# Deeper staging of the three-way bf16 split in the latent projection phase: one `val`/`rest` slot per job, with matching semaphore credits

A Trainium2 kernel in raw Bass, reviewed for correctness before it was run.

## The reference

~~~python
import numpy as np
import jax
import jax.numpy as jnp
def _softmax(x, axis=-1):
    return jax.nn.softmax(x, axis=axis)
def _gelu(x):
    return jax.nn.gelu(x, approximate=True)
def _silu(x):
    return jax.nn.silu(x)
def _sigmoid(x):
    return jax.nn.sigmoid(x)
def _layernorm(x, axis=-1, eps=1e-05):
    m = jnp.mean(x, axis=axis, keepdims=True)
    v = jnp.var(x, axis=axis, keepdims=True)
    return (x - m) / jnp.sqrt(v + eps)
def _scatter_add(tgt, idx, src, axis=0):
    return tgt.at[idx].add(src)
def _segment_sum(src, seg, n):
    return jax.ops.segment_sum(src, seg, n)
kernel_name = 'mk_sandwich_d2_jaxref_r8_be8f3e'
def setup_inputs(seed: int=0):
    np.random.seed(seed)
    _w = jnp.asarray
    def _L0_attn_setup():
        import jax, jax.numpy as jnp
        import numpy as np
        B, T, D, H = (1, 512, 128, 16)
        DK = D // H
        SCALE = 1.0 / float(np.sqrt(DK))
        NEG = -1000000000.0
        key = jax.random.key(seed)
        k1, k2, k3 = jax.random.split(key, 3)
        x = jax.random.normal(k1, (B, T, D), dtype=jnp.float32)
        Wqkv = jax.random.normal(k2, (3 * D, D), dtype=jnp.float32) * 0.02
        Wout = jax.random.normal(k3, (D, D), dtype=jnp.float32) * 0.02
        return {'x': x, 'Wqkv': Wqkv, 'Wout': Wout}
    _L0_attn_in = _L0_attn_setup()
    def _L0_ffn_setup():
        import jax, jax.numpy as jnp
        import numpy as np
        B, T, C = (2, 256, 128)
        H, D = (16, 64)
        CR = 8
        R = C // CR
        ROPE = D // 2
        NOPE = D - ROPE
        E, K, I, S = (8, 2, 64, 1)
        THETA = 100000.0
        EPS = 1e-05
        def _rmsnorm(x, w):
            rms = jnp.sqrt(jnp.mean(x * x, axis=-1, keepdims=True) + EPS)
            return w * (x / rms)
        def _rope(xh):
            d = xh.shape[-1]
            t = jnp.arange(xh.shape[2], dtype=jnp.float32)
            freqs = 1.0 / THETA ** (jnp.arange(0, d, 2, dtype=jnp.float32) / d)
            ang = jnp.outer(t, freqs)
            cos, sin = (jnp.cos(ang), jnp.sin(ang))
            xr = xh.reshape(xh.shape[:-1] + (d // 2, 2))
            x0, x1 = (xr[..., 0], xr[..., 1])
            rot = jnp.stack([x0 * cos - x1 * sin, x0 * sin + x1 * cos], axis=-1)
            return rot.reshape(xh.shape)
        def _attention(x, Wq, Wkva, Wkvb, Wo):
            b, t, _ = x.shape
            q = (x @ Wq).reshape(b, t, H, D).transpose(0, 2, 1, 3)
            ckv = x @ Wkva
            kv_latent, k_rope = (ckv[:, :, :R], ckv[:, :, R:])
            kv = (kv_latent @ Wkvb).reshape(b, t, H, NOPE).transpose(0, 2, 1, 3)
            k_rope = jnp.broadcast_to(k_rope[:, None, :, :], (b, H, t, ROPE))
            q_nope, q_rope = (q[..., :NOPE], q[..., NOPE:])
            q = jnp.concatenate([q_nope, _rope(q_rope)], axis=-1)
            k = jnp.concatenate([kv, _rope(k_rope)], axis=-1)
            v = jnp.concatenate([kv, jnp.zeros_like(k_rope)], axis=-1)
            att = jnp.einsum('bhqd,bhkd->bhqk', q, k) / jnp.sqrt(jnp.float32(D))
            mask = jnp.tril(jnp.ones((t, t), dtype=bool))
            att = jnp.where(mask, att, jnp.float32(-jnp.inf))
            att = jax.nn.softmax(att, axis=-1)
            y = jnp.einsum('bhqk,bhkd->bhqd', att, v)
            y = y.transpose(0, 2, 1, 3).reshape(b, t, H * D)
            return y @ Wo
        def _experts(x_flat, Wg, Wu, Wd):
            g = jax.nn.silu(jnp.einsum('nc,eci->nei', x_flat, Wg))
            u = jnp.einsum('nc,eci->nei', x_flat, Wu)
            return jnp.einsum('nei,eic->nec', g * u, Wd)
        def _moe(x, Wgate, expert_bias, Wg, Wu, Wd, sWg, sWu, sWd):
            b, t, c = x.shape
            xf = x.reshape(-1, c)
            shared = jnp.mean(_experts(xf, sWg, sWu, sWd), axis=1)
            logits = xf @ Wgate + expert_bias
            probs = jax.nn.softmax(logits, axis=-1)
            topk_p, topk_i = jax.lax.top_k(probs, K)
            topk_p = topk_p / jnp.sum(topk_p, axis=-1, keepdims=True)
            comb = jnp.sum(jax.nn.one_hot(topk_i, E, dtype=xf.dtype) * topk_p[..., None], axis=1)
            routed = jnp.einsum('ne,nec->nc', comb, _experts(xf, Wg, Wu, Wd))
            return (shared + routed).reshape(b, t, c)
        key = jax.random.key(seed)
        ks = jax.random.split(key, 16)
        w = lambda k, shp: jax.random.normal(k, shp, dtype=jnp.float32) * 0.02
        return {'x': jax.random.normal(ks[0], (B, T, C), dtype=jnp.float32), 'w_ln1': jnp.ones((C,), jnp.float32), 'Wq': w(ks[1], (C, H * D)), 'Wkva': w(ks[2], (C, R + ROPE)), 'Wkvb': w(ks[3], (R, H * NOPE)), 'Wo': w(ks[4], (H * D, C)), 'w_ln2': jnp.ones((C,), jnp.float32), 'Wgate': w(ks[5], (C, E)), 'expert_bias': jnp.zeros((E,), jnp.float32), 'Wg': w(ks[6], (E, C, I)), 'Wu': w(ks[7], (E, C, I)), 'Wd': w(ks[8], (E, I, C)), 'sWg': w(ks[9], (S, C, I)), 'sWu': w(ks[10], (S, C, I)), 'sWd': w(ks[11], (S, I, C))}
    _L0_ffn_in = _L0_ffn_setup()
    def _L1_attn_setup():
        import jax, jax.numpy as jnp
        import numpy as np
        N_HEAD = 16
        key = jax.random.key(seed)
        k1, k2 = jax.random.split(key)
        B, T, C = (4, 256, 128)
        x = jax.random.normal(k1, (B, T, C), dtype=jnp.float32)
        w_qkv = jax.random.normal(k2, (C, 3 * C), dtype=jnp.float32) * (1.0 / np.sqrt(C))
        return {'x': x, 'w_qkv': w_qkv}
    _L1_attn_in = _L1_attn_setup()
    def _L1_ffn_setup():
        import jax, jax.numpy as jnp
        import numpy as np
        D_MODEL, D_FF, RANK = (128, 512, 32)
        B, S = (4, 512)
        key = jax.random.key(seed)
        ks = jax.random.split(key, 7)
        return {'x': jax.random.normal(ks[0], (B, S, D_MODEL), dtype=jnp.float32), 'U1': jax.random.normal(ks[1], (D_MODEL, RANK), dtype=jnp.float32) * 0.02, 'V1': jax.random.normal(ks[2], (RANK, D_FF), dtype=jnp.float32) * 0.02, 'b1': jnp.zeros((D_FF,), dtype=jnp.float32), 'U2': jax.random.normal(ks[3], (D_FF, RANK), dtype=jnp.float32) * 0.02, 'V2': jax.random.normal(ks[4], (RANK, D_MODEL), dtype=jnp.float32) * 0.02, 'b2': jnp.zeros((D_MODEL,), dtype=jnp.float32)}
    _L1_ffn_in = _L1_ffn_setup()
    _d = {'L0_attn_x': _L0_attn_in['x'], 'L0_attn_Wqkv': _L0_attn_in['Wqkv'], 'L0_attn_Wout': _L0_attn_in['Wout'], 'L0_ffn_w_ln1': _L0_ffn_in['w_ln1'], 'L0_ffn_Wq': _L0_ffn_in['Wq'], 'L0_ffn_Wkva': _L0_ffn_in['Wkva'], 'L0_ffn_Wkvb': _L0_ffn_in['Wkvb'], 'L0_ffn_Wo': _L0_ffn_in['Wo'], 'L0_ffn_w_ln2': _L0_ffn_in['w_ln2'], 'L0_ffn_Wgate': _L0_ffn_in['Wgate'], 'L0_ffn_expert_bias': _L0_ffn_in['expert_bias'], 'L0_ffn_Wg': _L0_ffn_in['Wg'], 'L0_ffn_Wu': _L0_ffn_in['Wu'], 'L0_ffn_Wd': _L0_ffn_in['Wd'], 'L0_ffn_sWg': _L0_ffn_in['sWg'], 'L0_ffn_sWu': _L0_ffn_in['sWu'], 'L0_ffn_sWd': _L0_ffn_in['sWd'], 'L1_attn_w_qkv': _L1_attn_in['w_qkv'], 'L1_ffn_U1': _L1_ffn_in['U1'], 'L1_ffn_V1': _L1_ffn_in['V1'], 'L1_ffn_b1': _L1_ffn_in['b1'], 'L1_ffn_U2': _L1_ffn_in['U2'], 'L1_ffn_V2': _L1_ffn_in['V2'], 'L1_ffn_b2': _L1_ffn_in['b2']}
    _x0 = _d['L0_attn_x']
    _d['L0_attn_x'] = jax.random.normal(jax.random.fold_in(jax.random.key(seed), 1), (4, 1024, 128), dtype=_x0.dtype)
    del _x0
    return _d
def reference(L0_attn_x, L0_attn_Wqkv, L0_attn_Wout, L0_ffn_w_ln1, L0_ffn_Wq, L0_ffn_Wkva, L0_ffn_Wkvb, L0_ffn_Wo, L0_ffn_w_ln2, L0_ffn_Wgate, L0_ffn_expert_bias, L0_ffn_Wg, L0_ffn_Wu, L0_ffn_Wd, L0_ffn_sWg, L0_ffn_sWu, L0_ffn_sWd, L1_attn_w_qkv, L1_ffn_U1, L1_ffn_V1, L1_ffn_b1, L1_ffn_U2, L1_ffn_V2, L1_ffn_b2):
    def _L0_attn_ref(x, Wqkv, Wout):
        import jax, jax.numpy as jnp
        import numpy as np
        B, T, D, H = (1, 512, 128, 16)
        DK = D // H
        SCALE = 1.0 / float(np.sqrt(DK))
        NEG = -1000000000.0
        b, t, d = x.shape
        qkv = jnp.einsum('btd,ed->bte', x, Wqkv)
        qkv = qkv.reshape(b, t, 3, H, DK).transpose(2, 0, 3, 1, 4)
        q, k, v = (qkv[0], qkv[1], qkv[2])
        scores = jnp.einsum('bhtd,bhsd->bhts', q, k) * SCALE
        scores = jnp.clip(scores, -10.0, 10.0)
        mask = jnp.triu(jnp.full((t, t), NEG, dtype=scores.dtype), k=1)
        scores = scores + mask[None, None, :, :]
        attn = jax.nn.softmax(scores, axis=-1)
        out = jnp.einsum('bhts,bhsd->bhtd', attn, v)
        out = out.transpose(0, 2, 1, 3).reshape(b, t, d)
        return jnp.einsum('btd,ed->bte', out, Wout)
    def _L0_ffn_ref(x, w_ln1, Wq, Wkva, Wkvb, Wo, w_ln2, Wgate, expert_bias, Wg, Wu, Wd, sWg, sWu, sWd):
        import jax, jax.numpy as jnp
        import numpy as np
        B, T, C = (2, 256, 128)
        H, D = (16, 64)
        CR = 8
        R = C // CR
        ROPE = D // 2
        NOPE = D - ROPE
        E, K, I, S = (8, 2, 64, 1)
        THETA = 100000.0
        EPS = 1e-05
        def _rmsnorm(x, w):
            rms = jnp.sqrt(jnp.mean(x * x, axis=-1, keepdims=True) + EPS)
            return w * (x / rms)
        def _rope(xh):
            d = xh.shape[-1]
            t = jnp.arange(xh.shape[2], dtype=jnp.float32)
            freqs = 1.0 / THETA ** (jnp.arange(0, d, 2, dtype=jnp.float32) / d)
            ang = jnp.outer(t, freqs)
            cos, sin = (jnp.cos(ang), jnp.sin(ang))
            xr = xh.reshape(xh.shape[:-1] + (d // 2, 2))
            x0, x1 = (xr[..., 0], xr[..., 1])
            rot = jnp.stack([x0 * cos - x1 * sin, x0 * sin + x1 * cos], axis=-1)
            return rot.reshape(xh.shape)
        def _attention(x, Wq, Wkva, Wkvb, Wo):
            b, t, _ = x.shape
            q = (x @ Wq).reshape(b, t, H, D).transpose(0, 2, 1, 3)
            ckv = x @ Wkva
            kv_latent, k_rope = (ckv[:, :, :R], ckv[:, :, R:])
            kv = (kv_latent @ Wkvb).reshape(b, t, H, NOPE).transpose(0, 2, 1, 3)
            k_rope = jnp.broadcast_to(k_rope[:, None, :, :], (b, H, t, ROPE))
            q_nope, q_rope = (q[..., :NOPE], q[..., NOPE:])
            q = jnp.concatenate([q_nope, _rope(q_rope)], axis=-1)
            k = jnp.concatenate([kv, _rope(k_rope)], axis=-1)
            v = jnp.concatenate([kv, jnp.zeros_like(k_rope)], axis=-1)
            att = jnp.einsum('bhqd,bhkd->bhqk', q, k) / jnp.sqrt(jnp.float32(D))
            mask = jnp.tril(jnp.ones((t, t), dtype=bool))
            att = jnp.where(mask, att, jnp.float32(-jnp.inf))
            att = jax.nn.softmax(att, axis=-1)
            y = jnp.einsum('bhqk,bhkd->bhqd', att, v)
            y = y.transpose(0, 2, 1, 3).reshape(b, t, H * D)
            return y @ Wo
        def _experts(x_flat, Wg, Wu, Wd):
            g = jax.nn.silu(jnp.einsum('nc,eci->nei', x_flat, Wg))
            u = jnp.einsum('nc,eci->nei', x_flat, Wu)
            return jnp.einsum('nei,eic->nec', g * u, Wd)
        def _moe(x, Wgate, expert_bias, Wg, Wu, Wd, sWg, sWu, sWd):
            b, t, c = x.shape
            xf = x.reshape(-1, c)
            shared = jnp.mean(_experts(xf, sWg, sWu, sWd), axis=1)
            logits = xf @ Wgate + expert_bias
            probs = jax.nn.softmax(logits, axis=-1)
            topk_p, topk_i = jax.lax.top_k(probs, K)
            topk_p = topk_p / jnp.sum(topk_p, axis=-1, keepdims=True)
            comb = jnp.sum(jax.nn.one_hot(topk_i, E, dtype=xf.dtype) * topk_p[..., None], axis=1)
            routed = jnp.einsum('ne,nec->nc', comb, _experts(xf, Wg, Wu, Wd))
            return (shared + routed).reshape(b, t, c)
        x = x + _attention(_rmsnorm(x, w_ln1), Wq, Wkva, Wkvb, Wo)
        residual = x
        xn = _rmsnorm(x, w_ln2)
        x_out = _moe(xn, Wgate, expert_bias, Wg, Wu, Wd, sWg, sWu, sWd)
        return residual + x_out
    def _L1_attn_ref(x, w_qkv):
        import jax, jax.numpy as jnp
        import numpy as np
        N_HEAD = 16
        B, T, C = x.shape
        H = N_HEAD
        D = C // H
        qkv = x @ w_qkv
        q, k, v = jnp.split(qkv, 3, axis=2)
        q = q.reshape(B, T, H, D).transpose(0, 2, 1, 3)
        k = k.reshape(B, T, H, D).transpose(0, 2, 1, 3)
        v = v.reshape(B, T, H, D).transpose(0, 2, 1, 3)
        scale = np.float32(1.0 / np.sqrt(D))
        att = jnp.einsum('bhqd,bhkd->bhqk', q, k) * scale
        causal = jnp.tril(jnp.ones((T, T), dtype=bool))
        att = jnp.where(causal, att, -jnp.inf)
        att = jax.nn.softmax(att, axis=-1)
        out = jnp.einsum('bhqk,bhkd->bhqd', att, v)
        return out.transpose(0, 2, 1, 3).reshape(B, T, C)
    def _L1_ffn_ref(x, U1, V1, b1, U2, V2, b2):
        import jax, jax.numpy as jnp
        import numpy as np
        D_MODEL, D_FF, RANK = (128, 512, 32)
        B, S = (4, 512)
        P = jnp.einsum('bsd,dr->bsr', x, U1)
        H = jax.nn.gelu(jnp.einsum('bsr,rf->bsf', P, V1) + b1)
        Q = jnp.einsum('bsf,fr->bsr', H, U2)
        return jnp.einsum('bsr,rd->bsd', Q, V2) + b2
    x = L0_attn_x
    x = x + _layernorm(_L0_attn_ref(_layernorm(x, axis=-1), L0_attn_Wqkv, L0_attn_Wout), axis=-1)
    x = x + _layernorm(_L0_ffn_ref(_layernorm(x, axis=-1), L0_ffn_w_ln1, L0_ffn_Wq, L0_ffn_Wkva, L0_ffn_Wkvb, L0_ffn_Wo, L0_ffn_w_ln2, L0_ffn_Wgate, L0_ffn_expert_bias, L0_ffn_Wg, L0_ffn_Wu, L0_ffn_Wd, L0_ffn_sWg, L0_ffn_sWu, L0_ffn_sWd), axis=-1)
    x = x + _layernorm(_L1_attn_ref(_layernorm(x, axis=-1), L1_attn_w_qkv), axis=-1)
    x = x + _layernorm(_L1_ffn_ref(_layernorm(x, axis=-1), L1_ffn_U1, L1_ffn_V1, L1_ffn_b1, L1_ffn_U2, L1_ffn_V2, L1_ffn_b2), axis=-1)
    return x
_drawn_inputs = setup_inputs
def setup_inputs(seed=0):
    import zlib
    import numpy as np
    out = dict(_drawn_inputs(seed))
    spreads = {'L0_ffn_w_ln1': (1.0, 0.6),
     'L0_ffn_w_ln2': (1.0, 0.6),
     'L0_ffn_expert_bias': (0.0, 0.8),
     'L1_ffn_b1': (0.0, 0.8),
     'L1_ffn_b2': (0.0, 0.331)}
    factors = {'L0_ffn_Wq': 8.0,
     'L0_ffn_Wkva': 8.0,
     'L0_ffn_Wkvb': 8.0,
     'L0_ffn_Wo': 8.0,
     'L0_ffn_Wgate': 8.0,
     'L0_ffn_Wg': 8.0,
     'L0_ffn_Wu': 8.0,
     'L0_ffn_Wd': 8.0,
     'L0_ffn_sWg': 8.0,
     'L0_ffn_sWu': 8.0,
     'L0_ffn_sWd': 8.0,
     'L1_ffn_U1': 8.0,
     'L1_ffn_V1': 8.0,
     'L1_ffn_U2': 5.726,
     'L1_ffn_V2': 6.014}
    for name, (base, spread) in spreads.items():
        noise = np.random.default_rng([zlib.crc32(name.encode()), seed]).standard_normal(out[name].shape)
        drawn = base * np.exp(spread * noise) if base else spread * noise
        out[name] = jnp.asarray(drawn.astype(out[name].dtype))
    for name, factor in factors.items():
        out[name] = (out[name] * factor).astype(out[name].dtype)
    return out
~~~

## The kernel before

This version passed the check below.

Parts that the change does not touch are left out, as marked.

~~~python
from contextlib import ExitStack
import concourse.bass as bass
from concourse import mybir
import numpy as np
P = 128
F32 = mybir.dt.float32
BF16 = mybir.dt.bfloat16
ALU = mybir.AluOpType
ACT = mybir.ActivationFunctionType
AX_X = mybir.AxisListType.X
BATCH, T, C = 4, 1024, 128
TOK = BATCH * T
TILES = TOK // P
CH = 512
CT = CH // P
HALVES = T // CH
KB = T // P
HEADS, QUAD = 16, 4
NQ = HEADS // QUAD
ITEMS = BATCH * NQ
UNIT = CH
ROWS_P = (KB * (KB + 1) // 2) * P // UNIT
UNITS = ROWS_P * QUAD
VW = 32
EPS = 1e-5
BASE = 1
NEG = -1e30
QTERM = (0, 0, 0, 1, 1, 2)
KTERM = (0, 1, 2, 0, 1, 0)
LAT, ROPE, MD = 16, 32, 48
EXPERTS, TOPK, INNER = 8, 2, 64
PAIRS = EXPERTS // 2
RANK, DFF = 32, 512
# ... lines 34 to 64 left out
S_UNITS = key_major_units()
M_UNITS = query_major_units()
def build(nc, ins, consts, out):
    stack = ExitStack()
    with stack:
        def sb(name, shape, dt=F32):
            return stack.enter_context(nc.sbuf_tensor(name, shape, dt))
        phase_sems = []
        def sem(name):
            phase_sems.append(nc.alloc_semaphore(name=name))
# ... lines 75 to 80 left out
        def scratch(name, shape, dt=F32):
            return nc.dram_tensor(name, shape, dt, kind="Internal").ap()
# ... lines 83 to 103 left out
        FOLDED = ("wq_nope", "wkvb_z", "wo_nope")
        TABLES = ("cos_q", "sin_q", "cos_k", "sin_k")
# ... lines 106 to 108 left out
        ps = stack.enter_context(nc.psum_tensor("ps", [P, 8, UNIT], F32))
        pmax = sb("pmax", [P, QUAD, KB, 2])
        mx_sb = sb("mx_sb", [P, 2, QUAD * KB])
        MR = QUAD * KB
# ... lines 113 to 118 left out
        NB = 4
# ... lines 120 to 124 left out
        area_at = [0]
        def work(*shape, dt=F32, parts=P):
            n = int(np.prod(shape))
            words = n if dt == F32 else (n + 1) // 2
# ... lines 129 to 145 left out
        with nc.Block() as block:
# ... lines 147 to 153 left out
            def _(pool):
                nc.gpsimd.memset(zero_f[:, :], 0.0).then_inc(c_zero, 1)
                nc.gpsimd.memset(minus_half[:, :], -0.5).then_inc(c_const, 1)
                pool.wait_ge(c_zero, 1 + BASE)
                nc.gpsimd.affine_select(out=identity[:, :], in_=zero_f[:, :], compare_op=ALU.not_equal, fill=1.0,
                                        base=0, pattern=[[-1, P]], channel_multiplier=1).then_inc(c_const, 1)
                pool.wait_ge(c_const, 2 + BASE)
                nc.gpsimd.tensor_copy(ident_bf[:, :], identity[:, :]).then_inc(c_const, 1)
                nc.gpsimd.affine_select(out=zero_f[:, :], in_=zero_f[:, :], compare_op=ALU.is_ge, fill=NEG,
                                        base=0, pattern=[[-1, P]], channel_multiplier=1).then_inc(c_const, 1)
                pool.wait_ge(c_const, 4 + BASE)
                nc.gpsimd.tensor_copy(causal_bf[:, :], zero_f[:, :]).then_inc(c_bf, 1)
            @block.tensor
            def _(pe):
# ... lines 168 to 193 left out
        class Norm:
# ... lines 195 to 213 left out
            def inverse(self, pool, b, u):
                wait_alone(pool, self.s_mv, 2 * b + u + 1, (self.s_out, 2 * b))
                nc.gpsimd.tensor_scalar(self.ve[:, u, :], self.mv[:, u, :, 1], EPS, None, ALU.add).then_inc(self.s_ve, 1)
                pool.wait_ge(self.s_ve, 2 * b + u + 1 + BASE)
                nc.gpsimd.tensor_tensor(self.rstd[:, u, :], self.ve[:, u, :], minus_half[:, :], ALU.pow)\
                    .then_inc(self.s_rstd, 1)
            def apply(self, dve, b, u, src, dst):
# ... lines 221 to 225 left out
        class RootMean:
# ... lines 227 to 244 left out
            def inverse(self, pool, b, u):
                wait_alone(pool, self.s_ms, 2 * b + u + 1, (self.s_out, 2 * b))
                nc.gpsimd.tensor_scalar(self.ve[:, u, :], self.ms[:, u, :], EPS, None, ALU.add).then_inc(self.s_ve, 1)
                pool.wait_ge(self.s_ve, 2 * b + u + 1 + BASE)
                nc.gpsimd.tensor_tensor(self.rinv[:, u, :], self.ve[:, u, :], minus_half[:, :], ALU.pow)\
                    .then_inc(self.s_rinv, 1)
            def apply(self, act, b, u, src, dst, dst_free):
                wait_alone(act, self.s_rinv, 2 * b + u + 1, dst_free)
                for t in range(CT):
                    i = nc.scalar.activation(dst[:, t, :], src[:, t, :], ACT.Copy, scale=self.rinv[:, u, t:t + 1])
                i.then_inc(self.s_out, 1)
        def transpose_chunk(bank, src):
# ... lines 257 to 259 left out
        def project_heads8(name, wq, wk, wv):
# ... lines 261 to 263 left out
            xnT = work(2, CH)
            rest = work(2, 2, CH)
            parts = work(2, 2, 3, CH, dt=BF16)
            v_pad = work(2, CT, HEADS, VW)
            s_pad = sem(name + "_pad")
# ... lines 269 to 272 left out
            s_p1 = sem(name + "_p1")
            s_r1 = sem(name + "_r1")
            s_p2 = sem(name + "_p2")
            s_p3 = sem(name + "_p3")
            s_vp = sem(name + "_vp")
            s_st = [sem(name + f"_st{u}") for u in range(2)]
            with nc.Block() as block:
                @block.vector
                def _(dve):
# ... lines 282 to 284 left out
                    with dve.Fori(0, BATCH) as b:
# ... lines 286 to 290 left out
                        for u in range(2):
                            dve.wait_ge(s_p3, 4 * b + BASE)
                            for s in range(2):
                                dve.wait_ge(s_p1, 4 * b + 2 * u + s + 1 + BASE)
                                nc.vector.tensor_tensor(rest[:, u, s, :], ps[:, 2 + 2 * s + u, :],
                                                        parts[:, u, s, 0, :], ALU.subtract).then_inc(s_r1, 1)
                            dve.wait_ge(s_v, 2 * b + u + 1 + BASE)
                            dve.wait_ge(s_st[u], 16 * 7 * b + BASE)
                            nc.vector.tensor_copy(v_pad[:, u, :, :, 0:8],
                                                  ps[:, 6 + u, :].rearrange("p (t h d) -> p t h d", t=CT, h=HEADS))\
                                .then_inc(s_vp, 1)
                @block.gpsimd
                def _(pool):
                    with pool.Fori(0, BATCH) as b:
                        for u in range(2):
                            norm.inverse(pool, b, u)
                        for u in range(2):
                            for s in range(2):
                                pool.wait_ge(s_p2, 4 * b + 2 * u + s + 1 + BASE)
                                nc.gpsimd.tensor_tensor(parts[:, u, s, 2, :], rest[:, u, s, :], parts[:, u, s, 1, :],
                                                        ALU.subtract).then_inc(s_p3, 1)
                @block.tensor
                def _(pe):
                    with pe.Fori(0, BATCH) as b:
# ... lines 315 to 318 left out
                        for u in range(2):
                            pe.wait_ge(s_xT, 2 * b + u + 1 + BASE)
                            pe.wait_ge(s_r1, 4 * b + BASE)
                            for s, w in enumerate((wq, wk)):
                                nc.tensor.matmul(ps[:, 2 + 2 * s + u, :], w, xnT[:, u, :], start=True, stop=True)\
# ... lines 324 to 330 left out
                def _(act):
                    with act.Fori(0, BATCH) as b:
                        for u in range(2):
                            act.wait_ge(s_T, 2 * b + u + 1 + BASE)
                            act.wait_ge(s_v, 2 * b + BASE)
                            nc.scalar.activation(xnT[:, u, :], ps[:, u, :], ACT.Copy).then_inc(s_xT, 1)
                        for u in range(2):
                            act.wait_ge(s_st[u], 16 * 7 * b + BASE)
                            for s in range(2):
                                act.wait_ge(s_qk, 4 * b + 2 * u + s + 1 + BASE)
                                nc.scalar.activation(parts[:, u, s, 0, :], ps[:, 2 + 2 * s + u, :], ACT.Copy)\
                                    .then_inc(s_p1, 1)
                            for s in range(2):
                                act.wait_ge(s_r1, 4 * b + 2 * u + s + 1 + BASE)
                                nc.scalar.activation(parts[:, u, s, 1, :], rest[:, u, s, :], ACT.Copy)\
                                    .then_inc(s_p2, 1)
                @block.sync
                def _(sp):
                    sp.wait_ge(s_pad, 2 + BASE)
                    with sp.Fori(0, BATCH) as b:
                        for u in range(2):
                            sp.wait_ge(s_vp, 2 * b + u + 1 + BASE)
                            sp.dma_start(
                                v8_d[bass.ds(b * T + u * CH, CH), :].rearrange("(t p) w -> p t w", p=P),
                                v_pad[:, u, :, :, :].rearrange("p t h w -> p t (h w)")).then_inc(s_st[u], 16)
                            sp.wait_ge(s_p3, 4 * b + 2 * u + 2 + BASE)
                            for s, d in enumerate((q8_d, k8_d)):
                                for part in range(3):
                                    sp.dma_start(
                                        d[bass.ds(b * NQ, NQ), :, part, :, :, u * CH:(u + 1) * CH]
                                        .rearrange("n a d h t -> n a (d h) t"),
                                        parts[:, u, s, part, :]).then_inc(s_st[u], 16)
                    for u in range(2):
                        sp.wait_ge(s_st[u], 16 * 7 * BATCH + BASE)
        def attention(name, scale, latent, has_max, clip):
            S_BANKS, M_BANKS = (4, 2) if has_max else (6, 0)
            LEAD = 12
            o_bank, s_bank0, m_bank0 = 0, 2, 6
            PRING = 3
# ... lines 370 to 405 left out
            DIAGS = diags_before[-1]
# ... lines 407 to 414 left out
            def uses(b, i, off=0):
                return b + (i + off) // NB + 1
            def run_items(eng, item, first=None, rest=None):
                if first is not None:
                    first()
# ... lines 420 to 423 left out
                for i in range(1, NQ):
                    item(BATCH - 1, i, (BATCH - 1) * NQ + i)
                if rest is not None:
                    rest()
            def count_of(eng, b, i):
                if isinstance(b, int):
# ... lines 430 to 433 left out
            with nc.Block() as block:
# ... lines 435 to 530 left out
                def _(pe):
# ... lines 532 to 593 left out
                    def first():
                        pe.sem_inc(s_pv, PRING)
                        if has_max:
                            if not latent:
# ... lines 598 to 623 left out
                def _(act):
                    def item(b, i, last):
                        n = b * NQ + i
                        for t in range(UNITS):
# ... lines 628 to 631 left out
                            nc.scalar.activation(pr_buf[:, (g % PRING) * QUAD + j, :],
                                                 ps[:, s_bank0 + t % S_BANKS, :], ACT.Exp, scale=scale)\
                                .then_inc(s_e, 1)
                    run_items(act, item, lambda: act.sem_inc(s_e, S_BANKS))
                @block.gpsimd
                def _(pool):
                    def item(b, i, last):
                        n = b * NQ + i
                        for t in range(UNITS):
                            g, j = divmod(t, QUAD)
                            for k, q0, nq, off in diag[g]:
# ... lines 643 to 646 left out
                                blk = pr_buf[:, (g % PRING) * QUAD + j, off * P:(off + 1) * P]
                                nc.gpsimd.affine_select(out=blk, in_=blk, compare_op=ALU.is_ge, fill=0.0, base=0,
                                                        pattern=[[1, P]], channel_multiplier=-1).then_inc(s_sel, 1)
                    if has_max and not latent:
                        nc.gpsimd.memset(minus_one, -1.0).then_inc(s_one, 1)
                    if not latent:
                        clear(pool, (2, 3), s_clear[1])
                    run_items(pool, item)
                @block.vector
                def _(dve):
# ... lines 657 to 691 left out
                    def first():
                        if not latent:
                            clear(dve, (0, 1), s_clear[0])
                        if has_max:
                            dve.sem_inc(s_mr, M_BANKS)
                            nc.vector.memset(pmax[:, :, :, :], -3.0e38).then_inc(s_pi, 1)
                            if latent:
# ... lines 699 to 727 left out
        def finish_heads8(name, wo):
# ... lines 729 to 745 left out
            with nc.Block() as block:
# ... lines 747 to 755 left out
                def _(pe):
                    pe.sem_inc(s_rd, 0) if False else None
                    with pe.Fori(0, BATCH) as b:
                        for u in range(2):
# ... lines 760 to 779 left out
                def _(act):
                    if wo is not None:
                        with act.Fori(0, BATCH) as b:
                            for u in range(2):
                                act.wait_ge(s_T2, 2 * b + u + 1 + BASE)
                                act.wait_ge(s_y, 2 * b + BASE)
                                nc.scalar.activation(onT[:, u, :], ps[:, 2 + u, :], ACT.Copy).then_inc(s_c2, 1)
                            for u in range(2):
                                act.wait_ge(s_y, 2 * b + u + 1 + BASE)
                                act.wait_ge(s_res, 2 * b + BASE)
                                nc.scalar.activation(y[:, u, :, :].rearrange("p a b -> p (a b)"), ps[:, 4 + u, :],
                                                     ACT.Copy).then_inc(s_yc, 1)
                @block.gpsimd
                def _(pool):
                    with pool.Fori(0, BATCH) as b:
# ... lines 795 to 797 left out
                def _(dve):
                    dve.sem_inc(s_on, 2)
                    with dve.Fori(0, BATCH) as b:
                        for u in range(2):
# ... lines 802 to 809 left out
                                dve.wait_ge(s_rd, 8 * b + 4 * u + t + 1 + BASE)
                                nc.vector.tensor_tensor(
                                    on[:, u, t, :].rearrange("p (h d) -> p h d", d=8), o3[:, :, 0:8],
                                    rden[:, u, t, :].unsqueeze(2).to_broadcast([P, HEADS, 8]), ALU.mult)\
                                    .then_inc(s_on, 1)
                        for u in range(2):
                            if wo is not None:
                                dve.wait_ge(s_yc, 2 * b + u + 1 + BASE)
                            else:
                                dve.wait_ge(s_on, 8 * b + 4 * u + 4 + 2 + BASE)
                            norm.stats(dve, b, u, (y if wo is not None else on)[:, u, :, :])
                        for u in range(2):
                            src = (y if wo is not None else on)[:, u, :, :]
                            norm.apply(dve, b, u, src, src)
                            dve.wait_ge(norm.s_out, 2 * b + u + 1 + BASE)
                            nc.vector.tensor_tensor(tiles_of(x_res, b, u), tiles_of(x_res, b, u), src, ALU.add)\
                                .then_inc(s_res, 1)
        def project_latent():
            name = "pl"
            area_at[0] = 0
            norm = Norm(name + "ln")
            rms = RootMean(name + "rm")
            xr = work(2, CT, C)
            xrT = work(2, CH)
            JOBS = 7
            t_cos = work(2, CH)
            t_sin = work(2, CH)
            val = work(2, CH)
            rest = work(2, CH)
            parts = work(JOBS, 3, CH, dt=BF16)
            v_pad = work(2, CT, VW)
            xx = work(2, CT, C)
            table = {n: work(T, parts=consts[n].shape[0]) for n in TABLES}
            s_tab = sem(name + "_tab")
            s_xst = [sem(f"{name}_xst{u}") for u in range(2)]
            s_pad = sem(name + "_pad")
            s_T = sem(name + "_T")
            s_xT = sem(name + "_xT")
            s_v = sem(name + "_v")
            s_vp = sem(name + "_vp")
            s_vst = [sem(f"{name}_vst{u}") for u in range(2)]
            s_mm = sem(name + "_mm")
            s_cs = sem(name + "_cs")
            s_val = sem(name + "_val")
            s_p1 = sem(name + "_p1")
            s_r1 = sem(name + "_r1")
            s_p2 = sem(name + "_p2")
            s_p3 = sem(name + "_p3")
            s_st = [sem(f"{name}_st{j}") for j in range(JOBS)]
            tab = {True: ("cos_k", "sin_k"), False: ("cos_q", "sin_q")}
            def job(b, u, j):
                return b * 2 * JOBS + u * JOBS + j, (u * JOBS + j) % 2, (MD if j == 6 else P), j not in (4, 5)
            def stores(j):
                return 6 if j == JOBS - 1 else 3
            def behind(u, j, d):
                at = u * JOBS + j - d
                return divmod(at, JOBS) if 0 <= at < 2 * JOBS else None
            def run_chunks(eng, jobs, front, rest):
                for step in front:
                    step(0, 0)
                with eng.Fori(0, BATCH - 1) as b:
                    jobs(b, 0, (b, 1))
                    jobs(b, 1, (b + 1, 0))
                    rest(b)
                jobs(BATCH - 1, 0, (BATCH - 1, 1))
                jobs(BATCH - 1, 1, None)
                rest(BATCH - 1)
            def step_ahead(j, ahead, at):
                if ahead is not None and j in at:
                    at[j](*ahead)
            with nc.Block() as block:
                @block.vector
                def _(dve):
                    nc.vector.memset(v_pad, 0.0).then_inc(s_pad, 1)
                    dve.wait_ge(s_pad, 1 + BASE)
                    nc.vector.memset(v_pad[:, :, :, LAT:LAT + 1], 1.0).then_inc(s_pad, 1)
                    dve.sem_inc(s_cs, 2)
                    dve.wait_ge(s_tab, 16 * len(TABLES) + BASE)
                    def statistics(b, u):
                        norm.stats(dve, b, u, tiles_of(x_res, b, u))
                    def apply(b, u):
                        dve.wait_ge(rms.s_out, 2 * b + BASE)
                        dve.wait_ge(s_xst[u], 16 * b + BASE)
                        norm.apply(dve, b, u, tiles_of(x_res, b, u), xx[:, u, :, :])
                    def third_part(b, u, j):
                        n, r, rows, rot = job(b, u, j)
                        dve.wait_ge(s_p2, n + 1 + BASE)
                        nc.vector.tensor_tensor(parts[0:rows, j, 2, :], rest[0:rows, r, :],
                                                parts[0:rows, j, 1, :], ALU.subtract).then_inc(s_p3, 1)
                    def jobs(b, u, ahead):
                        dve.wait_ge(s_v, 2 * b + u + 1 + BASE)
                        dve.wait_ge(s_vst[u], 16 * b + BASE)
                        nc.vector.tensor_copy(v_pad[:, u, :, 0:LAT],
                                              ps[:, 2 + u, 0:CT * LAT].rearrange("p (t r) -> p t r", t=CT))\
                            .then_inc(s_vp, 1)
                        for j in range(JOBS):
                            n, r, rows, rot = job(b, u, j)
                            dve.wait_ge(s_mm, n + 1 + JOBS + BASE)
                            if rot:
                                dve.wait_ge(s_val, n + BASE)
                                cs, sn = tab[j == 6]
                                nc.vector.tensor_tensor(t_cos[0:rows, r, :], ps[0:rows, 4 + 2 * r, :],
                                                        table[cs][:, u * CH:(u + 1) * CH], ALU.mult)
                                nc.vector.tensor_tensor(t_sin[0:rows, r, :], ps[0:rows, 5 + 2 * r, :],
                                                        table[sn][:, u * CH:(u + 1) * CH], ALU.mult)\
                                    .then_inc(s_cs, 1)
                            else:
                                dve.wait_ge(s_r1, n + BASE)
                                nc.vector.tensor_copy(val[:, r, :], ps[:, 4 + 2 * r, :]).then_inc(s_cs, 1)
                            old = behind(u, j, 2)
                            if old is not None:
                                third_part(b, *old)
                            step_ahead(j, ahead, {0: statistics, 2: apply})
                    def drain(b):
                        for d in (2, 1):
                            third_part(b, 1, JOBS - d)
                    run_chunks(dve, jobs, (statistics, apply), drain)
                @block.gpsimd
                def _(pool):
                    pool.sem_inc(rms.s_go, 1)
                    pool.sem_inc(s_val, 1)
                    pool.sem_inc(s_r1, 1)
                    def first_rest(b, u, j):
                        n, r, rows, rot = job(b, u, j)
                        pool.wait_ge(s_p1, n + 1 + BASE)
                        pool.wait_ge(s_p3, n + 1 + BASE)
                        nc.gpsimd.tensor_tensor(rest[0:rows, r, :], val[0:rows, r, :],
                                                parts[0:rows, j, 0, :], ALU.subtract).then_inc(s_r1, 1)
                    def jobs(b, u, ahead):
                        for j in range(JOBS):
                            n, r, rows, rot = job(b, u, j)
                            if rot:
                                wait_alone(pool, s_cs, n + 1 + 2, (s_r1, n))
                                nc.gpsimd.tensor_tensor(val[0:rows, r, :], t_cos[0:rows, r, :],
                                                        t_sin[0:rows, r, :], ALU.add).then_inc(s_val, 1)
                            else:
                                pool.wait_ge(s_cs, n + 1 + 2 + BASE)
                                pool.sem_inc(s_val, 1)
                            old = behind(u, j, 1)
                            if old is not None:
                                first_rest(b, *old)
                            step_ahead(j, ahead, {0: lambda b, u: norm.inverse(pool, b, u),
                                                  3: lambda b, u: rms.inverse(pool, b, u)})
                    run_chunks(pool, jobs, (lambda b, u: norm.inverse(pool, b, u),
                                            lambda b, u: rms.inverse(pool, b, u)),
                               lambda b: first_rest(b, 1, JOBS - 1))
                @block.tensor
                def _(pe):
                    pe.sem_inc(s_mm, JOBS)
                    def turn(b, u):
                        pe.wait_ge(rms.s_out, 2 * b + u + 1 + BASE)
                        pe.wait_ge(s_xT, 2 * b + BASE)
                        transpose_chunk(u, xr[:, u, :, :]).then_inc(s_T, 1)
                    def jobs(b, u, ahead):
                        pe.wait_ge(s_xT, 2 * b + u + 1 + BASE)
                        pe.wait_ge(s_vp, 2 * b + BASE)
                        for t in range(CT):
                            i = nc.tensor.matmul(ps[:, 2 + u, t * LAT:(t + 1) * LAT],
                                                 xrT[:, u, t * P:(t + 1) * P], w_sb["wkva"][:, 0:LAT],
                                                 start=True, stop=True)
                        i.then_inc(s_v, 1)
                        for j in range(JOBS):
                            n, r, rows, rot = job(b, u, j)
                            pe.wait_ge(s_cs, n + 1 + BASE)
                            if j < 4:
                                wa, wb = w_sb["wq_rope"][:, j, :], w_sb["wq_rope_sw"][:, j, :]
                            elif j < 6:
                                wa = wabs[:, j - 4, :, :, :].rearrange("p a b c -> p (a b c)")
                            else:
                                wa, wb = w_sb["wkva"][:, :], w_sb["wkva_sw"][:, :]
                            i = nc.tensor.matmul(ps[0:rows, 4 + 2 * r, :], wa, xrT[:, u, :], start=True, stop=True)
                            if rot:
                                i = nc.tensor.matmul(ps[0:rows, 5 + 2 * r, :], wb, xrT[:, u, :],
                                                     start=True, stop=True)
                            i.then_inc(s_mm, 1)
                            step_ahead(j, ahead, {5: turn})
                    run_chunks(pe, jobs, (turn,), lambda b: None)
                @block.scalar
                def _(act):
                    def squares(b, u):
                        act.wait_ge(norm.s_out, 2 * b + u + 1 + BASE)
                        rms.squares(act, b, u, xx[:, u, :, :])
                    def apply(b, u):
                        rms.apply(act, b, u, xx[:, u, :, :], xr[:, u, :, :], (s_T, 2 * b))
                    def copy_turned(b, u):
                        act.wait_ge(s_T, 2 * b + u + 1 + BASE)
                        act.wait_ge(s_mm, JOBS * (2 * b + u) + BASE)
                        nc.scalar.activation(xrT[:, u, :], ps[:, u, :], ACT.Copy, scale=w_sb["ln1"][:, 0:1])\
                            .then_inc(s_xT, 1)
                    def second_part(b, u, j):
                        n, r, rows, rot = job(b, u, j)
                        act.wait_ge(s_r1, n + 2 + BASE)
                        nc.scalar.activation(parts[0:rows, j, 1, :], rest[0:rows, r, :], ACT.Copy)\
                            .then_inc(s_p2, 1)
                    def jobs(b, u, ahead):
                        for j in range(JOBS):
                            n, r, rows, rot = job(b, u, j)
                            act.wait_ge(s_val, n + 2 + BASE)
                            act.wait_ge(s_st[j], 16 * stores(j) * (2 * b + u) + BASE)
                            nc.scalar.activation(parts[0:rows, j, 0, :], val[0:rows, r, :], ACT.Copy)\
                                .then_inc(s_p1, 1)
                            old = behind(u, j, 1)
                            if old is not None:
                                second_part(b, *old)
                            step_ahead(j, ahead, {2: squares, 4: apply, 5: copy_turned})
                    run_chunks(act, jobs, (squares, apply, copy_turned), lambda b: second_part(b, 1, JOBS - 1))
                @block.sync
                def _(sp):
                    sp.wait_ge(s_pad, 2 + BASE)
                    sp.sem_inc(s_p3, 2)
                    for n in TABLES:
                        sp.dma_start(table[n], consts[n]).then_inc(s_tab, 16)
                    def store_xx(b, u):
                        sp.wait_ge(norm.s_out, 2 * b + u + 1 + BASE)
                        sp.dma_start(xx_d[bass.ds(b * T + u * CH, CH), :].rearrange("(t p) c -> p t c", p=P),
                                     xx[:, u, :, :]).then_inc(s_xst[u], 16)
                    def jobs(b, u, ahead):
                        sp.wait_ge(s_vp, 2 * b + u + 1 + BASE)
                        sp.dma_start(vm_d[bass.ds(b * T + u * CH, CH), :].rearrange("(t p) w -> p t w", p=P),
                                     v_pad[:, u, :, :]).then_inc(s_vst[u], 16)
                        tok = slice(u * CH, (u + 1) * CH)
                        for j in range(JOBS):
                            n, r, rows, rot = job(b, u, j)
                            wait_alone(sp, s_p3, n + 1 + 2)
                            if j < 4:
                                for part in range(3):
                                    sp.dma_start(qm_d[bass.ds(b * NQ + j, 1), part, LAT:MD, :, tok]
                                                 .rearrange("n r h t -> (n r h) t"),
                                                 parts[:, j, part, :]).then_inc(s_st[j], 16)
                            elif j < 6:
                                for part in range(3):
                                    sp.dma_start(qm_d[bass.ds(b * NQ + 2 * (j - 4), 2), part, 0:LAT, :, tok]
                                                 .rearrange("n r h t -> n (r h) t"),
                                                 parts[:, j, part, :]).then_inc(s_st[j], 16)
                            else:
                                for t in range(6):
                                    sp.dma_start(kterm_d[t // 2][bass.ds(b, 1), (t % 2) * MD:(t % 2 + 1) * MD, tok]
                                                 .rearrange("n r t -> (n r) t"),
                                                 parts[0:MD, j, KTERM[t], :]).then_inc(s_st[j], 16)
                            step_ahead(j, ahead, {0: store_xx})
                    run_chunks(sp, jobs, (store_xx,), lambda b: None)
                    for u in range(2):
                        sp.wait_ge(s_vst[u], 16 * BATCH + BASE)
                        sp.wait_ge(s_xst[u], 16 * BATCH + BASE)
                    for j in range(JOBS):
                        sp.wait_ge(s_st[j], 16 * stores(j) * 2 * BATCH + BASE)
        x2_res = v_buf[:, :, :].rearrange("p a b -> p (a b)").rearrange("p (t c) -> p t c", c=C)
        def finish_latent():
            name = "fl"
            area_at[0] = 0
            oT = work(2, NQ, CH)
# ... lines 1061 to 1073 left out
            with nc.Block() as block:
# ... lines 1075 to 1115 left out
                def _(act):
                    with act.Fori(0, BATCH) as b:
                        for u in range(2):
                            for half in range(2):
                                act.wait_ge(s_T2, 4 * b + 2 * u + half + 1 + BASE)
                                act.wait_ge(s_y, 2 * b + BASE)
                                nc.scalar.activation(onT[:, u, half, :], ps[:, 2 + 2 * u + half, :], ACT.Copy)\
                                    .then_inc(s_c2, 1)
                @block.vector
                def _(dve):
                    dve.sem_inc(s_on, 2)
                    with dve.Fori(0, BATCH) as b:
                        for u in range(2):
# ... lines 1129 to 1144 left out
        def experts():
# ... lines 1146 to 1149 left out
            GP = PAIRS + 1
# ... lines 1151 to 1178 left out
            GATE = 12
            with nc.Block() as block:
                @block.scalar
                def _(act):
                    with act.Fori(0, BATCH) as b:
# ... lines 1184 to 1187 left out
                        for u in range(2):
                            act.wait_ge(s_T, 2 * b + u + 1 + BASE)
                            act.wait_ge(s_gu, 2 * GP * b + BASE)
                            nc.scalar.activation(xrT[:, u, :], ps[:, 0, :], ACT.Copy, scale=w_sb["ln2"][:, 0:1])\
                                .then_inc(s_xT, 1)
                        for u in range(2):
                            act.wait_ge(s_g, GATE * (2 * b + u) + 3 + BASE)
                            nc.scalar.activation(prob[:, u, :, :], prob[:, u, :, :], ACT.Exp).then_inc(s_ex, 1)
                        for u in range(2):
                            act.wait_ge(s_cT, 2 * b + u + 1 + BASE)
                            nc.scalar.activation(combT[0:EXPERTS, u, :], ps[0:EXPERTS, 1, :], ACT.Copy)\
                                .then_inc(s_cc, 1)
                        for u in range(2):
                            for j in range(GP):
# ... lines 1202 to 1205 left out
                                nc.scalar.activation(silu[0:rows, (GP * u + j) % 2, :],
                                                     ps[0:rows, 2 + (GP * u + j) % 2, :], ACT.Silu).then_inc(s_si, 1)
                @block.gpsimd
                def _(pool):
                    pool.sem_inc(rms.s_go, 1)
                    with pool.Fori(0, BATCH) as b:
                        for u in range(2):
# ... lines 1213 to 1263 left out
                def _(dve):
                    dve.sem_inc(s_h, 2)
                    def gate(b, u):
                        c = [GATE * (2 * b + u)]
# ... lines 1268 to 1337 left out
        def low_rank_ffn():
# ... lines 1339 to 1342 left out
            FB = DFF // P
# ... lines 1344 to 1361 left out
            with nc.Block() as block:
                @block.vector
                def _(dve):
                    with dve.Fori(0, BATCH) as b:
# ... lines 1366 to 1387 left out
                        for u in range(2):
                            norm2.apply(dve, b, u, y[:, u, :, :], y[:, u, :, :])
                            dve.wait_ge(norm2.s_out, 2 * b + u + 1 + BASE)
                            nc.vector.tensor_tensor(tiles_of(x_res, b, u), tiles_of(x_res, b, u), y[:, u, :, :],
                                                    ALU.add).then_inc(s_res, 1)
                @block.gpsimd
                def _(pool):
                    with pool.Fori(0, BATCH) as b:
# ... lines 1396 to 1434 left out
                def _(act):
                    act.sem_inc(s_gl, 2)
                    with act.Fori(0, BATCH) as b:
                        for u in range(2):
                            act.wait_ge(s_T, 2 * b + u + 1 + BASE)
                            act.wait_ge(s_p, 2 * b + BASE)
                            nc.scalar.activation(xnT[:, u, :], ps[:, u, :], ACT.Copy).then_inc(s_xT, 1)
                        for u in range(2):
                            act.wait_ge(s_q, 2 * b + BASE)
# ... lines 1444 to 1528 left out
def kernel(**inputs):
# ... lines 1530 to 1533 left out
    x = nc.dram_tensor("in_x", arrays["in_x"].shape, F32, kind="ExternalInput").ap()
    consts = {}
    for n, v in lay_out(inputs).items():
        arrays["in_" + n] = v
        consts[n] = nc.dram_tensor("in_" + n, v.shape, F32, kind="ExternalInput").ap()
    out = nc.dram_tensor("out", (BATCH, T, C), F32, kind="ExternalOutput").ap()
# ... lines 1540 to 1542 left out
~~~

## The change

The latent projection phase splits each projected tile into three bf16 terms, passing it between Vector, GpSimd and Scalar through the fp32 buffers `val` and `rest`. The change gives each of the seven jobs of a chunk its own slot in both buffers, where there had been two alternating slots. The credits on `s_r1` and `s_p3` grow to `JOBS`, and the Vector engine takes its third part three jobs behind instead of two. Engines should then wait less for one another and overlap more jobs.

~~~diff
--- before.py
+++ after.py
@@ -833,10 +833,10 @@
             xrT = work(2, CH)
             JOBS = 7
             t_cos = work(2, CH)
             t_sin = work(2, CH)
-            val = work(2, CH)
-            rest = work(2, CH)
+            val = work(JOBS, CH)
+            rest = work(JOBS, CH)
             parts = work(JOBS, 3, CH, dt=BF16)
             v_pad = work(2, CT, VW)
             xx = work(2, CT, C)
             table = {n: work(T, parts=consts[n].shape[0]) for n in TABLES}
@@ -893,9 +893,9 @@
                         norm.apply(dve, b, u, tiles_of(x_res, b, u), xx[:, u, :, :])
                     def third_part(b, u, j):
                         n, r, rows, rot = job(b, u, j)
                         dve.wait_ge(s_p2, n + 1 + BASE)
-                        nc.vector.tensor_tensor(parts[0:rows, j, 2, :], rest[0:rows, r, :],
+                        nc.vector.tensor_tensor(parts[0:rows, j, 2, :], rest[0:rows, j, :],
                                                 parts[0:rows, j, 1, :], ALU.subtract).then_inc(s_p3, 1)
                     def jobs(b, u, ahead):
                         dve.wait_ge(s_v, 2 * b + u + 1 + BASE)
                         dve.wait_ge(s_vst[u], 16 * b + BASE)
@@ -913,35 +913,35 @@
                                 nc.vector.tensor_tensor(t_sin[0:rows, r, :], ps[0:rows, 5 + 2 * r, :],
                                                         table[sn][:, u * CH:(u + 1) * CH], ALU.mult)\
                                     .then_inc(s_cs, 1)
                             else:
-                                dve.wait_ge(s_r1, n + BASE)
-                                nc.vector.tensor_copy(val[:, r, :], ps[:, 4 + 2 * r, :]).then_inc(s_cs, 1)
-                            old = behind(u, j, 2)
+                                dve.wait_ge(s_r1, n + 1 + BASE)
+                                nc.vector.tensor_copy(val[:, j, :], ps[:, 4 + 2 * r, :]).then_inc(s_cs, 1)
+                            old = behind(u, j, 3)
                             if old is not None:
                                 third_part(b, *old)
                             step_ahead(j, ahead, {0: statistics, 2: apply})
                     def drain(b):
-                        for d in (2, 1):
+                        for d in (3, 2, 1):
                             third_part(b, 1, JOBS - d)
                     run_chunks(dve, jobs, (statistics, apply), drain)
                 @block.gpsimd
                 def _(pool):
                     pool.sem_inc(rms.s_go, 1)
                     pool.sem_inc(s_val, 1)
-                    pool.sem_inc(s_r1, 1)
+                    pool.sem_inc(s_r1, JOBS)
                     def first_rest(b, u, j):
                         n, r, rows, rot = job(b, u, j)
                         pool.wait_ge(s_p1, n + 1 + BASE)
                         pool.wait_ge(s_p3, n + 1 + BASE)
-                        nc.gpsimd.tensor_tensor(rest[0:rows, r, :], val[0:rows, r, :],
+                        nc.gpsimd.tensor_tensor(rest[0:rows, j, :], val[0:rows, j, :],
                                                 parts[0:rows, j, 0, :], ALU.subtract).then_inc(s_r1, 1)
                     def jobs(b, u, ahead):
                         for j in range(JOBS):
                             n, r, rows, rot = job(b, u, j)
                             if rot:
-                                wait_alone(pool, s_cs, n + 1 + 2, (s_r1, n))
-                                nc.gpsimd.tensor_tensor(val[0:rows, r, :], t_cos[0:rows, r, :],
+                                wait_alone(pool, s_cs, n + 1 + 2, (s_r1, n + 1))
+                                nc.gpsimd.tensor_tensor(val[0:rows, j, :], t_cos[0:rows, r, :],
                                                         t_sin[0:rows, r, :], ALU.add).then_inc(s_val, 1)
                             else:
                                 pool.wait_ge(s_cs, n + 1 + 2 + BASE)
                                 pool.sem_inc(s_val, 1)
@@ -997,17 +997,17 @@
                         nc.scalar.activation(xrT[:, u, :], ps[:, u, :], ACT.Copy, scale=w_sb["ln1"][:, 0:1])\
                             .then_inc(s_xT, 1)
                     def second_part(b, u, j):
                         n, r, rows, rot = job(b, u, j)
-                        act.wait_ge(s_r1, n + 2 + BASE)
-                        nc.scalar.activation(parts[0:rows, j, 1, :], rest[0:rows, r, :], ACT.Copy)\
+                        act.wait_ge(s_r1, n + 1 + JOBS + BASE)
+                        nc.scalar.activation(parts[0:rows, j, 1, :], rest[0:rows, j, :], ACT.Copy)\
                             .then_inc(s_p2, 1)
                     def jobs(b, u, ahead):
                         for j in range(JOBS):
                             n, r, rows, rot = job(b, u, j)
                             act.wait_ge(s_val, n + 2 + BASE)
                             act.wait_ge(s_st[j], 16 * stores(j) * (2 * b + u) + BASE)
-                            nc.scalar.activation(parts[0:rows, j, 0, :], val[0:rows, r, :], ACT.Copy)\
+                            nc.scalar.activation(parts[0:rows, j, 0, :], val[0:rows, j, :], ACT.Copy)\
                                 .then_inc(s_p1, 1)
                             old = behind(u, j, 1)
                             if old is not None:
                                 second_part(b, *old)
@@ -1015,9 +1015,9 @@
                     run_chunks(act, jobs, (squares, apply, copy_turned), lambda b: second_part(b, 1, JOBS - 1))
                 @block.sync
                 def _(sp):
                     sp.wait_ge(s_pad, 2 + BASE)
-                    sp.sem_inc(s_p3, 2)
+                    sp.sem_inc(s_p3, JOBS)
                     for n in TABLES:
                         sp.dma_start(table[n], consts[n]).then_inc(s_tab, 16)
                     def store_xx(b, u):
                         sp.wait_ge(norm.s_out, 2 * b + u + 1 + BASE)
@@ -1029,9 +1029,9 @@
                                      v_pad[:, u, :, :]).then_inc(s_vst[u], 16)
                         tok = slice(u * CH, (u + 1) * CH)
                         for j in range(JOBS):
                             n, r, rows, rot = job(b, u, j)
-                            wait_alone(sp, s_p3, n + 1 + 2)
+                            wait_alone(sp, s_p3, n + 1 + JOBS)
                             if j < 4:
                                 for part in range(3):
                                     sp.dma_start(qm_d[bass.ds(b * NQ + j, 1), part, LAT:MD, :, tok]
                                                  .rearrange("n r h t -> (n r h) t"),
~~~

## The check

The check is the build for the chip, then a run in the instruction-level simulator with its race detector on. The run must end, and the outputs must be finite and agree with the reference within bounds. The ways it can end:

A. it passes
B. a data race: two accesses to the same memory (SBUF, PSUM or DRAM) that nothing orders, a PSUM bank conflict among them
C. a semaphore race: a wait that different increments can meet, or an increment or clear that is not ordered with a wait and can change what the wait sees
D. deadlock or hang: instructions wait on each other for ever, whether the build finds the cycle, the simulator stops, or the run times out
E. NaN or inf turns up in an output or on the way
F. wrong values: finite, but they differ from the reference by more than the check allows
G. a read of memory that was never written or still holds another tile's data, or an access out of bounds
H. the build refuses the kernel: no space, an operand or instruction that the hardware rules do not allow, or a check of the builder such as low-precision accumulation
I. the chip stops the program with an error

## The review, before the run

Jobs are numbered n = 14b + 7u + j. Initial credits are now `s_cs` 2, `s_val` 1, `s_r1` 7, `s_p3` 7 and `s_mm` 7.

**`rest[j]`.** `first_rest(n)` waits for `s_p3` ≥ n+1, net of BASE. With 7 credits this means `third_part(n-7)` has finished. That in turn waited for `s_p2`, so `second_part(n-7)` has finished too. `second_part` waits for `n + 1 + JOBS` on `s_r1`, which is exactly `first_rest(n)`. Safe.

**`val[j]`.** A rewrite waits for `s_r1` ≥ n+1, which is `first_rest(n-7)`. That instruction waited for `s_p1`, so the Scalar read is covered as well. Safe.

**`parts`.** The `s_st[j]` wait covers the earlier stores. SP waits for `n + 1 + JOBS`, which is `third_part(n)`. Safe.

**`t_cos`/`t_sin` and PSUM.** These still use `r`. `s_val` ≥ n and `s_cs` ≥ n+1 are unchanged and mean job n-2.

**Two engines on `s_p3`.** SP adds the credits and DVE adds the rest. The first DVE increment follows `first_rest(0)`, which needs SP's credits. Ordered.

**Deadlock.** `third_part(n-3)` at DVE job n needs `second_part(n-3)`, which Scalar issues at its job n-2. The drain covers offsets 3, 2, 1 in order. `first_rest(n-1)` needs `third_part(n-8)`, issued at DVE job n-5 or in the drain. No cycle found.

**Space.** Five more slots of 2 KiB in each buffer add 20 KiB per partition. The listed `work` tiles go from about 66 to 86 KiB. The area's size is not shown, so some risk remains.

**Numerics and shapes.** Rows and operands are as before. Job 6 writes and reads only 48 rows of its slot.

**`s_val`, the least trusted place.** Rotating jobs increment it on completion of the GpSimd add. Jobs 4 and 5 use a bare `pool.sem_inc(s_val, 1)`. The Trainium skill's PSUM page says sequencer semaphore operations wait only for earlier instructions to be dispatched, not completed. Something else must therefore prove that add(3) is complete before job 4's bare increment.

The old code had such a proof. The increment follows `s_cs` for job 4, and the DVE copy behind it waited with `dve.wait_ge(s_r1, n + BASE)`. With one credit, `s_r1` ≥ 4 meant `first_rest(2)` had completed. GpSimd issues that after add(3), so add(3) was done.

The new wait is `n + 1` with seven credits, which proves only `first_rest(n-7)`. The chain is gone.

In most chunks `step_ahead` runs `rms.inverse` at j = 3, and its wait on its own `s_ve` drains GpSimd. The last call, `jobs(BATCH - 1, 1, None)`, has no such step.

There, n = 52 is the add for j = 3 and n = 53 is the bare increment. GpSimd's stream is:

1. add(52)
2. wait `s_p1` ≥ 52, which proves add(51)
3. wait `s_p3` ≥ 52, which proves `third_part(44)`
4. `first_rest(51)`
5. wait `s_cs` ≥ 56
6. `sem_inc`

DVE's copy(53) is behind `s_r1` ≥ 54, which is `first_rest(46)`. It is also behind `third_part(49)`, which reaches `first_rest(49)` and so only add(50). Nothing proves add(52).

Scalar's job 52 waits for `s_val` ≥ 54. The count is 53 after add(51), so either add(52) or the bare increment for 53 can supply the last one. If the bare one comes first, Scalar reads `val[3]` while the add is still writing it.

The timing makes this plausible. GpSimd does two two-input operations per rotating job and can lag, while DVE no longer waits for its `first_rest(51)` before copy(53).

A detector that tracks completion separately from issue should report two unordered increments able to meet one wait. If the simulator runs `sem_inc` only after earlier GpSimd work completes, the version passes.

Chances: A 27%, B 8%, C 48%, D 3%, E 1%, F 2%, G 1%, H 9%, I 1%.

Forecast: C.

## The result

The version failed with a semaphore race.

~~~text
SemaphoreRace: Activation (I-7593) waits for semaphore $122 pl_val >= 55, which can be met by Pool (I-7109) (incremented it to 55) and also by Pool (I-7114) (incremented it to 56): on hardware the wait may pass after either.
~~~

## The repair

A later version passed the same check. Against the failing version:

~~~diff
--- before.py
+++ after.py
@@ -938,18 +938,19 @@
                     def jobs(b, u, ahead):
                         for j in range(JOBS):
                             n, r, rows, rot = job(b, u, j)
                             if rot:
                                 wait_alone(pool, s_cs, n + 1 + 2, (s_r1, n + 1))
                                 nc.gpsimd.tensor_tensor(val[0:rows, j, :], t_cos[0:rows, r, :],
                                                         t_sin[0:rows, r, :], ALU.add).then_inc(s_val, 1)
                             else:
                                 pool.wait_ge(s_cs, n + 1 + 2 + BASE)
+                                pool.wait_ge(s_val, n + 1 + BASE)
                                 pool.sem_inc(s_val, 1)
                             old = behind(u, j, 1)
                             if old is not None:
                                 first_rest(b, *old)
                             step_ahead(j, ahead, {0: lambda b, u: norm.inverse(pool, b, u),
                                                   3: lambda b, u: rms.inverse(pool, b, u)})
                     run_chunks(pool, jobs, (lambda b, u: norm.inverse(pool, b, u),
                                             lambda b, u: rms.inverse(pool, b, u)),
                                lambda b: first_rest(b, 1, JOBS - 1))
~~~

## Why

The fault is a bare increment that can overtake an add. On `s_val`, the rotating jobs signal at the end of a GpSimd add: `t_sin[0:rows, r, :], ALU.add).then_inc(s_val, 1)`. Jobs 4 and 5 have no add, so GpSimd only runs `pool.sem_inc(s_val, 1)`. That increment says nothing about whether the add before it has completed.

The message can be counted out. Scalar's wait is `act.wait_ge(s_val, n + 2 + BASE)` and `BASE` is 1, so `>= 55` gives n = 52. With n = 14b + 7u + j, this is b = 3, u = 1, j = 3. Taking the semaphore to start at `BASE`, with one credit from `pool.sem_inc(s_val, 1)`, the increment of job n brings it to n + 3. The increment to 55 is then the add of job 52. The increment to 56 is the bare one of job 53 (j = 4). If the bare one lands first, it brings the count to 55 and Scalar can start reading `val[0:rows, j, :]` while the add is unfinished.

Before the change, a chain through Vector ruled this out. GpSimd's bare increment waits on `s_cs` for Vector's copy of job 53, and that copy waited for `s_r1` at `n + BASE` with one credit. At n = 53 this meant `first_rest(51)` had completed. GpSimd issues `first_rest(51)` after the add of job 52, so the add was done.

The change gave `s_r1` `JOBS` credits and made the wait `n + 1 + BASE`. At n = 53 that proves only `first_rest(46)`. The third part now lags by three, so Vector has passed `third_part(49)` before the copy, which reaches back only to the add of job 50. GpSimd's own waits in job 52 after the add are on `s_p1` (Scalar's copy of job 51) and `s_p3` (`third_part(44)`). None of them covers the add of job 52.

In the other chunks, `step_ahead` at j = 3 runs `rms.inverse`, whose wait on `s_ve` follows a GpSimd instruction issued after the add. The last call, `jobs(BATCH - 1, 1, None)`, has no step ahead. The reported wait lies in that call.

The repair's one added line is `pool.wait_ge(s_val, n + 1 + BASE)`, placed before the bare increment. At n = 53 it waits for 55, which only the add of job 52 can supply, because the bare increment stands behind the wait. This restores a true order on completion, so it is a cure and does not merely silence the check. For job 5 the same wait is already met by the ordered increments before it.

The per-job slots, the `s_p3` credits, `second_part`'s wait and the longer drain stay as they were, and the repaired version passed. They are not faults in themselves. What broke the chain was the looser `s_r1` distance.

The evidence does not settle whether any other wait would also have been reported, since one message is shown. It also does not show that the bad order occurred in the run; the tool says that either increment can meet the wait.

## On a chip

By the Trainium skill's PSUM page, a sequencer instruction's increment can fire while earlier engine work is in flight, so on a chip Scalar could read slot 3 of `val` while the add still writes it, and take old or mixed data into the first bf16 part. The code shows later parts computed from `val` minus that part, which may absorb some of the error; how wrong the output would be, and how often, was not run.

## The review in hindsight

The review was right in letter and in place. The deciding step was to treat the two increments of `s_val` as different in kind and to ask what proves that the add is complete before the bare one.

It then worked the old proof and the new one with numbers: `s_r1` used to reach `first_rest(2)` for job 4, and now reaches only `first_rest(n-7)`. It also saw that `rms.inverse` hides the gap wherever there is a step ahead, which led it to the last call and to jobs 52 and 53. Its count of 54 for Scalar's wait is net of `BASE`; with `BASE` it is the 55 of the message.

Its remaining doubt on this point was whether the simulator separates issue from completion for `sem_inc`. The message shows that the checker does not accept program order as the order of these two increments.

## What to carry to other kernels

When buffers are deepened and credits raised, list what each old wait proved beyond its own buffer: a loosened wait can remove an order that another semaphore relied on. Where one semaphore takes both completion increments and bare sequencer increments, put a wait for the earlier completions in front of each bare one. Check the last, peeled trip of a software pipeline on its own, because work that happens to drain an engine in other trips may be missing there.
